# A change to a kernel

A Trainium2 kernel in raw Bass. Each change is traced through the code before it is run; then its result is given, and at the end why.

## The inputs

From the reference program:

~~~python
kernel_name = 'mk_seq_preln_d1_jaxref_r8_f6f91c'
~~~

The reference program's inputs, by name, type and shape:

~~~text
L0_attn_x: float32 [16, 256, 128]
L0_attn_Wd_q_w: float32 [128, 64]
L0_attn_Wd_q_b: float32 [64]
L0_attn_Wu_q_w: float32 [64, 128]
L0_attn_Wu_q_b: float32 [128]
L0_attn_Wq_r_w: float32 [64, 128]
L0_attn_Wq_r_b: float32 [128]
L0_attn_Wk_r_w: float32 [128, 128]
L0_attn_Wk_r_b: float32 [128]
L0_attn_Wd_kv_w: float32 [128, 64]
L0_attn_Wd_kv_b: float32 [64]
L0_attn_Wu_k_w: float32 [64, 128]
L0_attn_Wu_k_b: float32 [128]
L0_attn_Wu_v_w: float32 [64, 128]
L0_attn_Wu_v_b: float32 [128]
L0_attn_Wo_w: float32 [128, 128]
L0_attn_Wo_b: float32 [128]
L0_ffn_gate_w: float32 [128, 24]
L0_ffn_gate_b: float32 [24]
L0_ffn_w1: float32 [24, 128, 512]
L0_ffn_b1: float32 [24, 512]
L0_ffn_w2: float32 [24, 512, 128]
L0_ffn_b2: float32 [24, 128]
~~~

## The kernel

This version passes the check below. Parts that the changes do not touch are left out, as marked.

~~~python
from contextlib import ExitStack
import numpy as np
import concourse.bass as bass
from concourse import mybir
F32 = mybir.dt.float32
BF16 = mybir.dt.bfloat16
U32 = mybir.dt.uint32
I32 = mybir.dt.int32
ALU = mybir.AluOpType
ACT = mybir.ActivationFunctionType
AX = mybir.AxisListType
P = 128
NB, S, D = 16, 256, 128
H, HD = 16, 8
DQ = 64
NE, DF, TOPK = 24, 512, 2
FC = DF // P
QT = S // P
T = NB * S
NT = T // P
NG = 4
NQ = H // NG
NP = 3
QW = NG * HD
# ... lines 25 to 27 left out
REG = T + P
ROWW = D + 4
TILES = (TOPK * T + NE * (P - 1)) // P
UNROLL = 4
TILES = -(-TILES // UNROLL) * UNROLL
CHUNK = 4
PADT, PLAN = 2, 15
C_ID, C_TRI, C_ONE = 0, P, 2 * P
C_COS = 3 * P
C_SIN = C_COS + 2 * S
# ... lines 38 to 42 left out
W_D = 0
W_U = W_D + P
W_KR = W_U + 5 * P
W_O = W_KR + 2 * P
W_G = W_O + P
# ... lines 48 to 55 stand in the diff
    c = np.zeros((P, NCONST), np.float32)
    p = np.arange(P)
    c[:, C_ID:C_ID + P] = np.eye(P)
    c[:, C_TRI:C_TRI + P] = p[:, None] < p[None, :]
    c[:, C_ONE:C_ONE + P] = 1.0
    ids = np.arange(D // 2, dtype=np.float32)
    theta = (np.float32(10000.0) ** (np.float32(-2.0) * ids) / np.float32(D // 2)).astype(np.float32)
    angle = (np.arange(S, dtype=np.float32)[:, None] * theta[None, :]).astype(np.float32)
# ... lines 64 to 67 left out
    for i in range(2):
        c[:, C_COS + i * S:C_COS + (i + 1) * S] = cos
        c[:, C_SIN + i * S:C_SIN + (i + 1) * S] = sin
    c[:, C_EXP:C_EXP + NE] = np.arange(NE)
    c[:, C_BASE:C_BASE + NE] = np.arange(NE) * REG
    c[:, C_PART] = p
    c[:, C_PAD] = TOPK * T
    return c
# ... lines 76 to 82 stand in the diff
        def ps(name, shape):
            return ctx.enter_context(nc.psum_tensor(name, shape, F32))
        def sem(name):
            return ctx.enter_context(nc.semaphore(name))
        dispatched = nc.dram_tensor("dispatched", ((NE + 1) * REG, ROWW), F32, kind="Internal").ap()
        parts_out = nc.dram_tensor("parts_out", (2, NP, D * S), BF16, kind="Internal").ap()
        results = nc.dram_tensor("results", (TOPK * T, D), F32, kind="Internal").ap()
        x_all = sb("x_all", [P, NT, D])
# ... lines 91 to 109 stand in the diff
        turn1 = sb("turn1", [P, 2 * S])
        turn2 = sb("turn2", [P, 2 * S])
        qk = sb("qk", [P, 2 * S])
        rest = sb("rest", [P, 2 * S])
        qkp = sb("qkp", [P, 2, NP, S], BF16)
        vst = sb("vst", [P, QT, D])
        vm = [sb(f"vm{i}", [P, QT, NQ, NG * 2 * QW]) for i in range(2)]
        mx = [sb(f"mx{i}", [P, QT, NG]) for i in range(2)]
# ... lines 118 to 128 left out
        mv2 = sb("mv2", [P, QT, 2])
        ve2 = sb("ve2", [P, QT])
        rstd2 = sb("rstd2", [P, QT])
# ... lines 132 to 147 left out
        table = sb("table", [1, 2, P], I32)
        ends = sb("ends", [1, NE], I32)
        padt = sb("padt", [P, ROWW])
        gates = sb("gates", [P, NT, TOPK])
        gtmp = sb("gtmp", [P, 2, NT])
# ... lines 153 to 159 stand in the diff
        s2 = [ps(f"s2_{i}", [P, QT, S]) for i in range(2)]
        pv = [ps(f"pv{i}", [P, 2, S]) for i in range(2)]
        pa = ps("pa", [P, 512])
        pb = ps("pb", [P, 512])
        tps = [pa, pb]
        hps = s2
        yps = s1
        def own_columns(i, first):
            v = vm[i][:, :, :, :]
            return bass.AP(tensor=v.tensor, offset=v.offset + first,
                           ap=[v.ap[0], [NG * 2 * QW, QT * NQ], [2 * QW + HD, NG], [1, HD]])
# ... lines 171 to 178 stand in the diff
        sums_done, inv_st = sem("sums_done"), sem("inv_st")
        max_in = [sem(f"max_in{j}") for j in range(NQ)]
        part1_done, rest_done, part2_done, part3_done = sem("part1_done"), sem("rest_done"), sem("part2_done"), sem("part3_done")
        stored_parts, spread_in, neg_st = sem("stored_parts"), sem("spread_in"), sem("neg_st")
        s2_full, exp_done, pv_full, norm_st = sem("s2_full"), sem("exp_done"), sem("pv_full"), sem("norm_st")
        ln1_st, rstd1_st, xn_done, xb_done = sem("ln1_st"), sem("rstd1_st"), sem("xn_done"), sem("xb_done")
        xT_full, xT_done, ct_full, ct_done = sem("xT_full"), sem("xT_done"), sem("ct_full"), sem("ct_done")
        r1_full, r1_done, r2_full, r2_done = sem("r1_full"), sem("r1_done"), sem("r2_full"), sem("r2_done")
        turn_st, qk_full, qk_done = sem("turn_st"), sem("qk_full"), sem("qk_done")
        v_full, vst_done, v_done = sem("v_full"), sem("vst_done"), sem("v_done")
        wo_full, x2_done, ln2_st, rstd2_st, xn2_done = sem("wo_full"), sem("x2_done"), sem("ln2_st"), sem("rstd2_st"), sem("xn2_done")
# ... lines 190 to 196 stand in the diff
        tT_full, tT_done, ridx_done, w1_done = sem("tT_full"), sem("tT_done"), sem("ridx_done"), sem("w1_done")
        h_full, gelu_done, y_full, y_done = sem("h_full"), sem("gelu_done"), sem("y_full"), sem("y_done")
        back = [sem(f"back{i}") for i in range(NT // CHUNK)]
        weighed, summed, final, stored = sem("weighed"), sem("summed"), sem("final"), sem("stored")
        def wait(eng, s, value):
            if isinstance(value, int) and value <= 0:
                return
            eng.wait_ge(s, value)
        def known_count(eng, value):
            return value if isinstance(value, int) else eng.compute_val(value)
        def wait_apart(eng, s, value):
            if isinstance(value, int):
                wait(eng, s, value)
                return
            value = known_count(eng, value)
            eng.wait_ge(ld_c, 16)
            eng.wait_ge(s, value)
        def pipeline(eng, step):
            step(0, 0)
            step(1, 1)
            with eng.Fori(0, (NB - 4) // 2) as i:
                for odd in range(2):
                    step(i * 2 + (2 + odd), odd)
            for b in range(NB - 2, NB + 2):
                step(b, b % 2)
        def tile_pipeline(eng, step):
            turns = TILES // UNROLL
            for k in range(UNROLL):
                step(0, k)
            with eng.Fori(1, turns - 1) as turn:
                for k in range(UNROLL):
                    step(turn, k)
# ... lines 229 to 235 stand in the diff
                self.n = self.turn * UNROLL + self.slot
                self.pair = self.slot % 2
                self.real = not isinstance(self.n, int) or 0 <= self.n < TILES
        def expert_of(eng, tile):
            return eng.value_load(table[0:1, 0, bass.ds(tile.n, 1)], min_val=0, max_val=NE - 1)
        class Held:
            def __init__(self, b):
                known = isinstance(b, int)
                self.attend, self.lead, self.project = (not known or b + i < NB for i in range(3))
                self.route, self.send = (not known or 0 <= b - i < NB for i in (1, 2))
        def leading(b, s, q):
# ... lines 247 to 252 stand in the diff
            xv = x_in.rearrange("p (t d) -> p t d", t=NT)
            sp.dma_start(x_all[:, 0:2 * QT, :], xv[:, 0:2 * QT, :]).then_inc(ld_x0, 16)
            sp.dma_start(consts[:, :], c_in).then_inc(ld_c, 16)
            sp.dma_start(wts[:, :], w_in).then_inc(ld_w, 16)
            sp.dma_start(brow[:, :], r_in.partition_broadcast(P)).then_inc(ld_r, 16)
            sp.dma_start(x_all[:, 2 * QT:NT, :], xv[:, 2 * QT:NT, :]).then_inc(ld_x, 16)
            sp.dma_start(rows[:, :, :], rows_in.rearrange("p (t k) -> p t k", t=NT)).then_inc(ld_x, 16)
            w1v = w1_in.rearrange("p (e f) -> p e f", e=NE)
            w2v = w2_in.rearrange("p (e c d) -> p e c d", e=NE, c=FC)
            def spread_rows(m, s):
                done, read, scored = (known_count(sp, n) for n in ((m + 1), m * SPREAD, (m - 1) * H))
                stores = known_count(sp, (m + 1) * 16)
                wait(sp, part3_done, done)
# ... lines 266 to 272 left out
                for i in range(NP):
                    sp.dma_start(qrows[s][w * i:w * (i + 1), :, :],
                                 q[i][None, :].broadcast_to([NP, D * S])).then_inc(spread_in, 16)
                sp.dma_start(krows[s][0:KR, :, :],
                             k.rearrange("i f -> (i f)")[None, :].broadcast_to([NP, NP * D * S])).then_inc(spread_in, 16)
            def add_maxima(m, s, j):
                wait(sp, mt_done, m * NQ + (j + 1))
                sp.dma_start(qrows[s][KR:KR + NP, NG * j:NG * j + NG, :], mrow[j % 2][:, :]).then_inc(max_in[j], 16)
            def step(b, s):
                held = Held(b)
                for q in range(NQ):
                    if held.lead if q == NQ - 1 else held.attend:
# ... lines 285 to 297 stand in the diff
            sp.wait_ge(s2_full, NB * H)
            for e in range(0, free, 4):
# ... lines 300 to 309 stand in the diff
                t = Tile(turn, k, 0)
                if not t.real:
                    return
                first = sp.value_load(table[0:1, 1, bass.ds(t.n, 1)], min_val=0, max_val=NE * REG)
                wait(sp, tT_full, t.n - (UNROLL - 1))
                wait(sp, ridx_done, t.n - (UNROLL - 1))
                sp.dma_start(tin[t.slot][:, :], dispatched[bass.ds(first, P), :]).then_inc(tile_in[t.slot], 16)
            tile_pipeline(sp, step)
            for u in range(UNROLL):
                sp.wait_ge(tile_out[u], 16 * (TILES // UNROLL))
            sp.wait_ge(w1_done, TILES)
            rv = results.rearrange("(t p k) d -> p t (k d)", p=P, k=TOPK)
            for c in range(NT // CHUNK):
                sp.dma_start(chunk(c).rearrange("p t k d -> p t (k d)"), rv[:, c * CHUNK:(c + 1) * CHUNK, :]).then_inc(back[c], 16)
            ov = out.rearrange("p (t d) -> p t d", t=NT)
            for c in range(NT // CHUNK):
                sp.wait_ge(final, c + 1)
                sp.dma_start(ov[:, c * CHUNK:(c + 1) * CHUNK, :], x_all[:, c * CHUNK:(c + 1) * CHUNK, :]).then_inc(stored, 16)
            sp.wait_ge(stored, 16 * (NT // CHUNK))
        @block.tensor
        def _(pe):
            def pass1(m, s, h):
                if h == 0:
                    wait(pe, spread_in, (m + 1) * SPREAD)
                wait(pe, max_done, m * H + (h - 1))
                for t in range(QT):
                    mm = nc.tensor.matmul(s1[h % 2][:, t, :], qrows[s][0:KR, h, t * P:(t + 1) * P],
                                          krows[s][0:KR, h, :], start=True, stop=True)
                mm.then_inc(s1_full, 1)
# ... lines 339 to 345 left out
            def pass2(b, s, h):
                if h % NG == 0:
                    wait(pe, max_in[h // NG], (b + 1) * 16)
# ... lines 349 to 373 left out
            def rotary(b, turned, full):
                if turned:
                    wait(pe, r1_done, b + 1)
# ... lines 377 to 382 left out
            def plain(b):
                wait(pe, r2_done, b + 1)
# ... lines 385 to 418 left out
            def step(b, s):
                held = Held(b)
# ... lines 421 to 474 left out
            pe.wait_ge(ld_c, 16)
            pe.wait_ge(ld_w, 16)
            pe.wait_ge(set_v, 8)
            for m in range(2):
                x_turned(m)
# ... lines 480 to 489 stand in the diff
            pipeline(pe, step)
            pe.wait_ge(plan_st, PLAN)
            pe.wait_ge(rank_done, NB + 1)
            for i in range(2):
                mm = nc.tensor.transpose(pa[0:1, i * P:(i + 1) * P], place_[:, i:i + 1], ident)
            mm.then_inc(table_full, 1)
            pe.wait_ge(table_done, 1)
            pe.wait_ge(ld_w2, 80)
            def turn_tile(t):
                wait(pe, tile_in[t.slot], (t.turn + 1) * 16)
                wait(pe, tT_done, t.n - 1)
                nc.tensor.transpose(tps[t.pair][:, 0:P], tin[t.slot][:, 0:D], ident).then_inc(tT_full, 1)
            def hidden(t):
                wait(pe, tT_done, t.n + 1)
                wait(pe, w1_done, t.n + 1)
# ... lines 505 to 511 stand in the diff
                wait(pe, y_done, t.n - 1)
                for c in range(FC):
                    mm = nc.tensor.matmul(yps[t.pair][:, 0, 0:D], hT[t.pair][:, c, :],
                                          w2[:, bass.ds(e, 1), c, :].rearrange("p o d -> p (o d)"), start=(c == 0), stop=(c == FC - 1))
                mm.then_inc(y_full, 1)
            def tile_step(turn, k):
                after, now, before = Tile(turn, k, 1), Tile(turn, k, 0), Tile(turn, k, -1)
# ... lines 519 to 529 left out
        def _(act):
            def exponents(b, h):
                if h % NG == 0:
                    wait(act, pv_full, b * H + (h - NG))
# ... lines 534 to 556 left out
            def take_sums(b, s):
                wait(act, pv_full, (b + 1) * H)
                wait(act, norm_st, b)
                for j in range(NQ):
                    r = QW * (2 * (j % 2) + 1)
                    last = nc.scalar.copy(sums[QW * j:QW * (j + 1), :], pv[s][r:r + QW, j // 2, :])
                last.then_inc(sums_done, 1)
# ... lines 564 to 566 left out
            def step(b, s):
                held = Held(b)
# ... lines 569 to 589 left out
            act.wait_ge(ld_w, 16)
            for m in range(2):
                wait(act, vst_done, m)
                take_xT(m)
                take_ct(m)
                first_part(m)
# ... lines 596 to 601 stand in the diff
            def tile_step(turn, k):
                t = Tile(turn, k, 0)
                if not t.real:
                    return
                e = expert_of(act, t)
                wait(act, h_full, t.n + 1)
                wait(act, y_full, t.n - 1)
                for c in range(FC):
                    last = nc.scalar.activation(hT[t.pair][:, c, :], hps[t.pair][:, :, :].rearrange("p a s -> p (a s)")[:, c * P:(c + 1) * P],
                                                ACT.Gelu, bias=wts[:, bass.ds(e * FC + (W_B1 + c), 1)])
                last.then_inc(gelu_done, 1)
            tile_pipeline(act, tile_step)
        @block.vector
        def _(dve):
            def maximum(m, s, j, g):
                h = NG * j + g
                wait(dve, s1_full, m * H + (h + 1))
                nc.vector.tensor_reduce(mx[j % 2][:, :, g], s1[h % 2][:, :, :], AX.X, ALU.max).then_inc(max_done, 1)
            def split_maxima(m, s, j):
                n = m * NQ + j
                x, xp = mx[j % 2][:, :, :], mxp[j % 2]
                wait(dve, max_done, m * H + NG * (j + 1))
                wait(dve, mt_full, n - 1)
                nc.vector.tensor_copy(xp[:, :, 0, :], x).then_inc(split_st, 1)
                wait(dve, split_st, n * 3 + 1)
                nc.vector.tensor_tensor(xp[:, :, 1, :], x, xp[:, :, 0, :], ALU.subtract).then_inc(split_st, 1)
                nc.vector.tensor_tensor(mrest[:, :, :], x, xp[:, :, 0, :], ALU.subtract).then_inc(split_st, 1)
                wait(dve, split_st, n * 3 + 3)
                nc.vector.tensor_tensor(xp[:, :, 2, :], mrest[:, :, :], xp[:, :, 1, :], ALU.subtract).then_inc(split_done, 1)
            def stats(b, st, mv, done):
                for t in range(QT):
                    nc.vector.bn_stats(st[:, t, :], x_all[:, bass.ds(b * QT + t, 1), :].rearrange("p o d -> p (o d)")).then_inc(done, 1)
# ... lines 634 to 645 stand in the diff
                wait(dve, turn_st, b * 2)
                if free:
                    wait(dve, qk_done, b)
                nc.vector.tensor_tensor(turn[:, :], pb[:, :], consts[:, col:col + 2 * S], ALU.mult).then_inc(done, 1)
            def take_qk(b):
                wait(dve, qk_full, b + 1)
                wait(dve, turn_st, (b + 1) * 2)
                wait(dve, rest_done, b)
                nc.vector.tensor_tensor(qk[:, :], pb[:, :], turn1[:, :], ALU.add).then_inc(qk_done, 1)
            def take_values(b):
                wait(dve, v_full, b + 1)
                wait(dve, v_done, b)
                nc.vector.tensor_tensor(vst[:, :, :], pb[:, 0:S].rearrange("p (t d) -> p t d", t=QT),
                                        brow[:, None, R_V:R_V + P].broadcast_to([P, QT, D]), ALU.add).then_inc(vst_done, 1)
            def normalise_out(b, s):
# ... lines 661 to 664 left out
                for j in range(NQ):
                    o, r = slice(QW * j, QW * (j + 1)), 2 * QW * (j % 2)
                    last = nc.vector.tensor_tensor(outT[o, :], pv[s][r:r + QW, j // 2, :], sums[o, :], ALU.mult)
                last.then_inc(norm_st, 1)
            def take_out(b):
# ... lines 670 to 672 left out
                nc.vector.tensor_tensor(xs, pa[:, 0:S].rearrange("p (t d) -> p t d", t=QT), xs, ALU.add).then_inc(x2_done, 1)
                wait_apart(dve, x2_done, b + 1)
                stats(b, st2, mv2, ln2_st)
            def normalise_rows(b):
                wait(dve, rstd2_st, (b + 1) * 2)
                wait(dve, sent, b * (QT * TOPK * 16))
                for t in range(QT):
                    src = x_all[:, bass.ds(b * QT + t, 1), :].broadcast_to([P, TOPK, D])
                    last = nc.vector.tensor_scalar(pay[:, t, :, 0:D], src, mv2[:, t, 0:1], rstd2[:, t:t + 1],
                                                   ALU.subtract, ALU.mult)
                last.then_inc(xn2_done, 1)
            TOP = 8
            def choose(b):
                wait(dve, gate_full, b + 1)
                nc.vector.tensor_tensor(sc[:, :, :], pa[:, 0:QT * NE].rearrange("p (t e) -> p t e", t=QT),
                                        brow[:, None, R_G:R_G + NE].broadcast_to([P, QT, NE]), ALU.add).then_inc(sc_done, 1)
# ... lines 689 to 694 left out
                nc.vector.tensor_copy(top_all[:, bass.ds(b * QT, QT), :], top8[:, :, 0:TOPK]).then_inc(top_st, 1)
                wait(dve, top_st, b * TOP + 5)
                nc.vector.tensor_copy(argf[:, :, :], arg8[:, :, 0:TOPK]).then_inc(top_st, 1)
                wait(dve, top_st, b * TOP + 6)
                nc.vector.tensor_tensor(oh[:, :, :], argf[:, :, :].rearrange("p t k -> p (t k)")[:, :, None].broadcast_to([P, QT * TOPK, NE]),
                                        consts[:, None, C_EXP:C_EXP + NE].broadcast_to([P, QT * TOPK, NE]), ALU.is_equal).then_inc(top_st, 1)
# ... lines 701 to 703 left out
                nc.vector.tensor_tensor(chosen[:, :, :], ov[:, :, 0, :], ov[:, :, 1, :], ALU.add).then_inc(chosen_done, 1)
                nc.vector.engine_nop().then_inc(top_st, 1)
            POS = 3
            def place(b, s):
                wait(dve, rank_full, b + 1)
                wait(dve, rank_done, b + 1)
                nc.vector.tensor_tensor(rk[s][:, :, :], pa[:, 0:(QT + 1) * NE].rearrange("p (t e) -> p t e", e=NE),
                                        rk[1 - s][:, QT:QT + 1, :].broadcast_to([P, QT + 1, NE]), ALU.add).then_inc(rank_done, 1)
                wait(dve, rank_done, b + 2)
                nc.vector.tensor_tensor(ohrk[:, :, :].rearrange("p (t k) e -> p t k e", k=TOPK),
                                        oh[:, :, :].rearrange("p (t k) e -> p t k e", k=TOPK),
                                        rk[s][:, 0:QT, None, :].broadcast_to([P, QT, TOPK, NE]), ALU.mult).then_inc(pos_st, 1)
                wait(dve, pos_st, b * POS + 1)
                nc.vector.tensor_reduce(posf[:, :], ohrk[:, :, :], AX.X, ALU.add).then_inc(pos_st, 1)
                wait(dve, pos_st, b * POS + 2)
# ... lines 719 to 726 stand in the diff
                    if held.route and (q, g) == (3, 0):
                        normalise_rows(b - 1)
                    if held.project and (q, g) == (2, 3):
                        take_qk(b + 2)
                    if lead:
                        maximum(*leading(b, s, q), g)
                        if g == NG - 1:
                            split_maxima(*leading(b, s, q))
                    if held.project:
# ... lines 736 to 741 left out
                        elif (q, g) == (3, 0):
                            take_values(b + 2)
                    if held.send and (q, g) == (0, 3):
                        place(b - 2, s)
                    if held.route:
                        if (q, g) == (1, 0):
                            normalise_out(b - 1, 1 - s)
                        elif (q, g) == (2, 0):
# ... lines 750 to 762 stand in the diff
            nc.vector.tensor_copy(ident16[:, :], ident).then_inc(set_v, 1)
            nc.vector.tensor_copy(rk[1][:, QT, :], consts[:, C_BASE:C_BASE + NE]).then_inc(rank_done, 1)
            nc.vector.memset(pay[:, :, :, D:ROWW], 0.0).then_inc(set_v, 1)
            normalise_x(0)
            dve.wait_ge(ld_w, 16)
            for i in range(2):
                c = W_B + 1 + 3 * i
                nc.vector.tensor_scalar(biasqk[:, i, :], consts[:, C_COS:C_COS + S], wts[:, c + 1:c + 2], wts[:, c:c + 1],
                                        ALU.mult, ALU.add).then_inc(bias_st, 1)
            dve.wait_ge(bias_st, 2)
            for i in range(2):
# ... lines 774 to 804 stand in the diff
            link(nc.vector.tensor_copy(count[:, 1, :], counti[:, :]))
            link(nc.vector.tensor_tensor_scan(count[:, 2, :], consts[:, C_ONE:C_ONE + NE], count[:, 1, :], 0.0, ALU.mult, ALU.add))
            part = consts[:, C_PART:C_PART + 1]
            link(nc.vector.tensor_scalar(past[:, 0, :], count[:, 2, :], part, None, ALU.is_le))
            link(nc.vector.tensor_tensor(past[:, 1, :], past[:, 0, :], count[:, 1, :], ALU.mult))
            link(nc.vector.tensor_reduce(place_[:, 2:4], past[:, :, :], AX.X, ALU.add))
            link(nc.vector.tensor_scalar(place_[:, 0:1], place_[:, 2:3], float(NE - 1), None, ALU.min))
            link(nc.vector.tensor_tensor(place_[:, 3:4], part, place_[:, 3:4], ALU.subtract))
            link(nc.vector.tensor_scalar(place_[:, 2:3], place_[:, 2:3], float(REG), None, ALU.mult))
            link(nc.vector.scalar_tensor_tensor(place_[:, 1:2], place_[:, 3:4], float(P), place_[:, 2:3], ALU.mult, ALU.add))
            link(nc.vector.tensor_scalar(place_[:, 1:2], place_[:, 1:2], float(NE * REG), None, ALU.min))
# ... lines 816 to 824 stand in the diff
                nc.vector.tensor_copy(tT[t.pair][:, :], tps[t.pair][:, 0:P]).then_inc(tT_done, 1)
# ... lines 826 to 848 stand in the diff
            take_tile(t0)
            tile_pipeline(dve, tile_step)
            dve.wait_ge(gexp_done, 1)
            nc.vector.tensor_scalar(gtmp[:, 0, :], gtmp[:, 1, :], 1.0, None, ALU.add).then_inc(gate_st, 1)
            dve.wait_ge(gate_st, 2)
            nc.vector.reciprocal(gates[:, :, 0], gtmp[:, 0, :]).then_inc(gate_st, 1)
            dve.wait_ge(gate_st, 3)
            nc.vector.tensor_tensor(gates[:, :, 1], gtmp[:, 1, :], gates[:, :, 0], ALU.mult).then_inc(gate_st, 1)
            dve.wait_ge(gate_st, 4)
            for c in range(NT // CHUNK):
                dve.wait_ge(back[c], 16)
                y = chunk(c).rearrange("p t k d -> p (t k) d")
                g = gates[:, c * CHUNK:(c + 1) * CHUNK, :].rearrange("p t k -> p (t k)")[:, :, None]
                nc.vector.tensor_tensor(y, y, g.broadcast_to([P, CHUNK * TOPK, D]), ALU.mult).then_inc(weighed, 1)
                dve.wait_ge(weighed, c + 1)
# ... lines 864 to 874 stand in the diff
                nc.gpsimd.tensor_tensor(xs, xs, brow[:, None, R_O:R_O + D].broadcast_to([P, QT, D]), ALU.add).then_inc(xb_done, 1)
            def sum_turns(b):
                wait(pool, r1_done, b + 1)
                wait(pool, r2_done, b + 1)
                nc.gpsimd.tensor_tensor(turn1[:, :], turn1[:, :], turn2[:, :], ALU.add).then_inc(turn_st, 1)
                wait(pool, turn_st, b * 2 + 1)
                nc.gpsimd.tensor_tensor(turn1[:, :], turn1[:, :], biasqk[:, :, :].rearrange("p i s -> p (i s)"),
                                        ALU.add).then_inc(turn_st, 1)
            def leave(b):
                wait(pool, part1_done, b + 1)
                wait(pool, part3_done, b)
                nc.gpsimd.tensor_tensor(rest[:, :].rearrange("p (z s) -> p z s", z=2), qk[:, :].rearrange("p (z s) -> p z s", z=2),
                                        qkp[:, :, 0, :], ALU.subtract).then_inc(rest_done, 1)
            def third_part(b):
                wait(pool, part2_done, b + 1)
                nc.gpsimd.tensor_tensor(qkp[:, :, 2, :], rest[:, :].rearrange("p (z s) -> p z s", z=2),
                                        qkp[:, :, 1, :], ALU.subtract).then_inc(part3_done, 1)
            def give_values(b, s):
                wait(pool, vst_done, b + 1)
                wait_apart(pool, pv_full, (b - 1) * H)
                nc.gpsimd.tensor_copy(own_columns(s, 0),
                                      vst[:, :, :].rearrange("p t (j g d) -> p (t j) g d", j=NQ, g=NG)).then_inc(v_done, 1)
            def send(b, s):
                wait(pool, xn2_done, b + 1)
                nc.gpsimd.tensor_copy(pay[:, :, :, D].bitcast(U32),
                                      rows[:, bass.ds(b * QT, QT), :]).then_inc(idx_done, 1)
                wait(pool, idx_done, b + 1)
                wait_apart(pool, pos_st, (b + 1) * 3)
                for t in range(QT):
                    for k in range(TOPK):
                        n = t * TOPK + k
                        nc.gpsimd.indirect_dma_start(
                            dispatched, bass.IndirectOffsetOnAxis(ap=pos[:, n:n + 1], axis=0),
# ... lines 908 to 915 stand in the diff
                    give_values(b + 1, 1 - s)
                if held.project:
# ... lines 918 to 924 stand in the diff
            nc.gpsimd.memset(powers[:, 0, :], -0.5).then_inc(set_p, 1)
# ... lines 926 to 934 stand in the diff
            pool.wait_ge(bias_st, 4)
            for m in range(2):
                add_out_bias(m)
                sum_turns(m)
                leave(m)
# ... lines 940 to 945 stand in the diff
                t = Tile(turn, k, -1)
                if not t.real:
                    return
                wait_apart(pool, y_done, t.n + 1)
                nc.gpsimd.indirect_dma_start(results, bass.IndirectOffsetOnAxis(ap=ridx[t.slot][:, 0:1], axis=0),
                                             yo[t.slot][:, :], None, bounds_check=TOPK * T - 1,
                                             oob_is_err=False).then_inc(tile_out[t.slot], 16)
            tile_pipeline(pool, tile_step)
            for c in range(NT // CHUNK):
                pool.wait_ge(summed, c + 1)
                xs = x_all[:, c * CHUNK:(c + 1) * CHUNK, :]
                nc.gpsimd.tensor_tensor(xs, xs, chunk(c)[:, :, 0, :], ALU.add).then_inc(final, 1)
def kernel(**inputs):
# ... lines 959 to 968 left out
    upper = np.concatenate([heads(a["attn_Wu_q_w"]), heads(a["attn_Wq_r_w"]), heads(turned(a["attn_Wq_r_w"]))], 1)
    lower = np.concatenate([heads(a["attn_Wu_k_w"]), a["attn_Wu_v_w"]], 1)
    b1 = a["ffn_b1"].reshape(NE, FC, P).transpose(2, 0, 1).reshape(P, NE * FC)
    weights = np.concatenate([
        a["attn_Wd_q_w"], a["attn_Wd_kv_w"], np.pad(upper, ((0, DQ), (0, 0))), np.pad(lower, ((DQ, 0), (0, 0))),
        heads(a["attn_Wk_r_w"]), heads(turned(a["attn_Wk_r_w"])), a["attn_Wo_w"], a["ffn_gate_w"], b1,
# ... lines 975 to 984 stand in the diff
    aps = [nc.dram_tensor("in_" + k, v.shape, mybir.dt.from_np(v.dtype), kind="ExternalInput").ap() for k, v in arrays.items()]
    out = nc.dram_tensor("out", (P, NT * D), F32, kind="ExternalOutput").ap()
    build(nc, *aps, out)
    r = run_bass_kernel_spmd(nc, [{"in_" + k: v for k, v in arrays.items()}], core_ids=[0])
    got = r.results[0]["out"]
    return got.reshape(P, NT, D).transpose(1, 0, 2).reshape(NB, S, D)
~~~

## The check

Each version is built for the chip and then run in the instruction-level simulator with its race detector on. The run must end, and the outputs must be finite and agree with the reference within bounds. A version can fail by a data race, a semaphore race, a deadlock, NaN or inf, wrong values, a read of memory that it has not written, or a refusal by the build. The simulator fills memory that was never written with NaN and refuses most reads of bytes that still belong to an earlier tile.

## Change 1, to the kernel above

~~~diff
--- before.py
+++ after.py
@@ -48,8 +48,8 @@
 W_B1 = W_G + NE
 W_B = W_B1 + NE * FC
 NW = W_B + 7
-R_V, R_O, R_G, R_B2 = 0, P, 2 * P, 2 * P + NE
-NR = R_B2 + NE * D
+R_V, R_O, R_G = 0, P, 2 * P
+NR = R_G + NE
 def by_dimension():
     return np.arange(D).reshape(H, HD).T.reshape(-1)
 def shape_constants():
@@ -76,7 +76,7 @@
 def result_rows():
     p, t, k = np.ogrid[0:P, 0:NT, 0:TOPK]
     return (TOPK * (P * t + p) + k).astype(np.uint32).reshape(P, NT * TOPK)
-def build(nc, x_in, w_in, r_in, w1_in, w2_in, c_in, rows_in, out):
+def build(nc, x_in, w_in, r_in, b2_in, w1_in, w2_in, c_in, rows_in, out):
     with ExitStack() as ctx:
         def sb(name, shape, dt=F32):
             return ctx.enter_context(nc.sbuf_tensor(name, shape, dt))
@@ -91,19 +91,19 @@
         consts = sb("consts", [P, NCONST])
         wts = sb("wts", [P, NW])
         brow = sb("brow", [P, NR])
-        w1 = sb("w1", [P, NE, DF])
+        w1 = sb("w1", [P, NE, DF + D])
         w2 = sb("w2", [P, NE, FC, D])
         rows = sb("rows", [P, NT, TOPK], U32)
         top_all = sb("top_all", [P, NT, TOPK])
         tri16 = sb("tri16", [P, P], BF16)
         one16 = sb("one16", [P, P], BF16)
         ident16 = sb("ident16", [P, P], BF16)
-        powers = sb("powers", [P, 2, QT])
+        powers = sb("powers", [P, 2, NT])
         biasqk = sb("biasqk", [P, 2, S])
-        st1 = sb("st1", [P, QT, 6])
-        mv1 = sb("mv1", [P, QT, 2])
-        ve1 = sb("ve1", [P, QT])
-        rstd1 = sb("rstd1", [P, QT])
+        st1 = sb("st1", [P, NT, 6])
+        mv1 = sb("mv1", [P, NT, 2])
+        ve1 = sb("ve1", [P, NT])
+        rstd1 = sb("rstd1", [P, NT])
         xn = sb("xn", [P, QT, D])
         xnT = sb("xnT", [P, S])
         ct = sb("ct", [P, S])
@@ -153,7 +153,8 @@
         tin = [sb(f"tin{i}", [P, ROWW]) for i in range(UNROLL)]
         ridx = [sb(f"ridx{i}", [P, 1], U32) for i in range(UNROLL)]
         tT = [sb(f"tT{i}", [P, P]) for i in range(2)]
-        w1s = [sb(f"w1s{i}", [P, DF]) for i in range(2)]
+        w1s = [vm[i // 2][:, :, :, :].rearrange("p t j f -> p (t j f)")[:, i % 2 * (DF + D):(i % 2 + 1) * (DF + D)]
+               for i in range(UNROLL)]
         hT = [pr[i][:, :, 0, 0:P] for i in range(2)]
         yo = [sb(f"yo{i}", [P, D]) for i in range(UNROLL)]
         s1 = [ps(f"s1_{i}", [P, QT, S]) for i in range(2)]
@@ -171,8 +172,8 @@
         ident = consts[:, C_ID:C_ID + P]
         mturn = pa[0:NP * NG, 0:S]
         SPREAD = 16 * (NP + 1)
-        ld_x0, ld_c, ld_w, ld_x, ld_r, ld_w1, ld_w2 = (sem(n) for n in (
-            "ld_x0", "ld_c", "ld_w", "ld_x", "ld_r", "ld_w1", "ld_w2"))
+        ld_x0, ld_c, ld_w, ld_x, ld_r, ld_w1, ld_b2, ld_w2 = (sem(n) for n in (
+            "ld_x0", "ld_c", "ld_w", "ld_x", "ld_r", "ld_w1", "ld_b2", "ld_w2"))
         set_v, set_p, bias_st = sem("set_v"), sem("set_p"), sem("bias_st")
         s1_full, max_done, split_st, split_done = sem("s1_full"), sem("max_done"), sem("split_st"), sem("split_done")
         mt_full, mt_done = sem("mt_full"), sem("mt_done")
@@ -190,7 +191,7 @@
         x2T_full, x2T_done, gate_full, sc_done = sem("x2T_full"), sem("x2T_done"), sem("gate_full"), sem("sc_done")
         top_st, chosen_done, rank_full, rank_done = sem("top_st"), sem("chosen_done"), sem("rank_full"), sem("rank_done")
         pos_st, idx_done, sent = sem("pos_st"), sem("idx_done"), sem("sent")
-        plan_st, table_full, table_done, pads_out = sem("plan_st"), sem("table_full"), sem("table_done"), sem("pads_out")
+        plan_st, table_full, table_done, pads_out, ends_done = sem("plan_st"), sem("table_full"), sem("table_done"), sem("pads_out"), sem("ends_done")
         gate_st, gexp_done = sem("gate_st"), sem("gexp_done")
         tile_in = [sem(f"tile_in{i}") for i in range(UNROLL)]
         tile_out = [sem(f"tile_out{i}") for i in range(UNROLL)]
@@ -229,7 +230,8 @@
             for k in range(UNROLL + 1):
                 step(turns - 1 + k // UNROLL, k % UNROLL)
         def chunk(c):
-            return w1[:, 2 * c:2 * c + 2, :].rearrange("p a f -> p (a f)").rearrange("p (t k d) -> p t k d", t=CHUNK, k=TOPK)
+            n = CHUNK * TOPK * D
+            return w1[:, :, :].rearrange("p e f -> p (e f)")[:, c * n:(c + 1) * n].rearrange("p (t k d) -> p t k d", t=CHUNK, k=TOPK)
         class Tile:
             def __init__(self, turn, k, ahead):
                 self.turn, self.slot = turn + (k + ahead) // UNROLL, (k + ahead) % UNROLL
@@ -247,6 +249,12 @@
             return (b, s, q + 2) if q < 2 else (b + 1, 1 - s, q - 2)
         def turning(b, s, q):
             return (b, s, q + 1) if q < NQ - 1 else (b + 1, 1 - s, 0)
+        def pad(eng, first):
+            eng.wait_ge(ends_done, 1)
+            with eng.Fori(0, NE // 8) as i:
+                for k in range(4):
+                    end = eng.value_load(ends[0:1, bass.ds(i * 4 + (first + k), 1)], min_val=0, max_val=NE * REG - P)
+                    eng.dma_start(dispatched[bass.ds(end, P), :], padt[:, :]).then_inc(pads_out, 16)
         block = ctx.enter_context(nc.Block())
         @block.sync
         def _(sp):
@@ -285,13 +293,14 @@
                         add_maxima(*turning(b, s, q))
                 if not isinstance(b, int):
                     e = (b - 2) * (NE // (NB - 4))
-                    sp.dma_start(w1[:, bass.ds(e, NE // (NB - 4)), :], w1v[:, bass.ds(e, NE // (NB - 4)), :]).then_inc(ld_w1, 16)
+                    sp.dma_start(w1[:, bass.ds(e, NE // (NB - 4)), 0:DF], w1v[:, bass.ds(e, NE // (NB - 4)), :]).then_inc(ld_w1, 16)
                 if held.project:
                     spread_rows(b + 2, s)
             sp.wait_ge(neg_st, 1)
             spread_rows(0, 0)
             spread_rows(1, 1)
             add_maxima(0, 0, 0)
+            sp.dma_start(w1[:, :, DF:DF + D], b2_in.partition_broadcast(P).rearrange("p (e d) -> p e d", e=NE)).then_inc(ld_b2, 16)
             free = 2 * H * S // DF
             sp.dma_start(w2[:, free:NE, :, :], w2v[:, free:NE, :, :]).then_inc(ld_w2, 16)
             pipeline(sp, step)
@@ -300,10 +309,7 @@
                 sp.dma_start(w2[:, e:e + 4, :, :], w2v[:, e:e + 4, :, :]).then_inc(ld_w2, 16)
             sp.wait_ge(plan_st, PADT)
             sp.dma_start(dispatched[NE * REG:NE * REG + P, :], padt[:, :]).then_inc(pads_out, 16)
-            sp.wait_ge(table_done, 2)
-            with sp.Fori(0, NE) as e:
-                end = sp.value_load(ends[0:1, bass.ds(e, 1)], min_val=0, max_val=NE * REG - P)
-                sp.dma_start(dispatched[bass.ds(end, P), :], padt[:, :]).then_inc(pads_out, 16)
+            pad(sp, 0)
             sp.wait_ge(pads_out, 16 * (NE + 1))
             sp.wait_ge(sent, QT * TOPK * 16 * NB)
             def step(turn, k):
@@ -480,10 +486,11 @@
                 compress(m)
                 rotary(m, 0, r1_full)
                 rotary(m, 1, r2_full)
+                if m == 1:
+                    for h in range(NG):
+                        pass1(0, 0, h)
                 plain(m)
                 values(m)
-            for h in range(NG):
-                pass1(0, 0, h)
             turn_max(0, 0, 0)
             for h in range(NG, 2 * NG):
                 pass1(0, 0, h)
@@ -505,7 +512,7 @@
                 wait(pe, gelu_done, t.n - 1)
                 for c in range(FC):
                     mm = nc.tensor.matmul(hps[t.pair][:, :, :].rearrange("p a s -> p (a s)")[:, c * P:(c + 1) * P],
-                                          w1s[t.pair][:, c * P:(c + 1) * P], tT[t.pair][:, :], start=True, stop=True)
+                                          w1s[t.slot][:, c * P:(c + 1) * P], tT[t.pair][:, :], start=True, stop=True)
                 mm.then_inc(h_full, 1)
             def result(t, e):
                 wait(pe, gelu_done, t.n + 1)
@@ -596,6 +603,8 @@
                 second_part(m)
             take_maxima(0, 0, 0)
             pipeline(act, step)
+            act.wait_ge(plan_st, PADT)
+            pad(act, NE // 2)
             act.wait_ge(gate_st, 1)
             nc.scalar.activation(gtmp[:, 1, :], gtmp[:, 0, :], ACT.Exp).then_inc(gexp_done, 1)
             act.wait_ge(table_done, 1)
@@ -634,12 +643,19 @@
                 wait_apart(dve, done, b * 2 * QT + QT)
                 for t in range(QT):
                     nc.vector.bn_aggr(mv[:, t, :], st[:, t, :]).then_inc(done, 1)
+            def stats_x(first, last, before):
+                for t in range(first, last):
+                    nc.vector.bn_stats(st1[:, t, :], x_all[:, t, :]).then_inc(ln1_st, 1)
+                dve.wait_ge(ln1_st, before + last - first)
+                for t in range(first, last):
+                    nc.vector.bn_aggr(mv1[:, t, :], st1[:, t, :]).then_inc(ln1_st, 1)
             def normalise_x(b):
-                wait(dve, rstd1_st, (b + 1) * 2)
+                dve.wait_ge(rstd1_st, 2 if isinstance(b, int) and b < 2 else 4)
                 wait(dve, xT_full, b)
                 for t in range(QT):
                     last = nc.vector.tensor_scalar(xn[:, t, :], x_all[:, bass.ds(b * QT + t, 1), :].rearrange("p o d -> p (o d)"),
-                                                   mv1[:, t, 0:1], rstd1[:, t:t + 1], ALU.subtract, ALU.mult)
+                                                   mv1[:, bass.ds(b * QT + t, 1), 0:1].rearrange("p o d -> p (o d)"),
+                                                   rstd1[:, bass.ds(b * QT + t, 1)], ALU.subtract, ALU.mult)
                 last.then_inc(xn_done, 1)
             def take_rotary(b, full, turn, col, done, free):
                 wait(dve, full, b + 1)
@@ -719,8 +735,6 @@
                 nc.vector.tensor_copy(pos[:, :], posf[:, :]).then_inc(pos_st, 1)
             def step(b, s):
                 held = Held(b)
-                if held.project:
-                    stats(b + 2, st1, mv1, ln1_st)
                 for h in range(H):
                     q, g = divmod(h, NG)
                     lead = held.attend if q < 2 else held.lead
@@ -750,13 +764,19 @@
                             take_out(b - 1)
                         elif (q, g) == (3, 3):
                             choose(b - 1)
+            links = [0]
+            def link(ins):
+                links[0] += 1
+                ins.then_inc(plan_st, 1)
+                dve.wait_ge(plan_st, links[0])
             for i in range(2):
                 nc.vector.memset(vm[i][:, :, :, :], 0.0).then_inc(set_v, 1)
             dve.wait_ge(set_v, 2)
             for i in range(2):
                 nc.vector.memset(own_columns(i, QW), 1.0).then_inc(set_v, 1)
             dve.wait_ge(ld_x0, 16)
-            stats(0, st1, mv1, ln1_st)
+            early = 2 * QT
+            stats_x(0, early, 0)
             dve.wait_ge(ld_c, 16)
             nc.vector.tensor_copy(tri16[:, :], consts[:, C_TRI:C_TRI + P]).then_inc(set_v, 1)
             nc.vector.tensor_copy(one16[:, :], consts[:, C_ONE:C_ONE + P]).then_inc(set_v, 1)
@@ -774,31 +794,33 @@
                 c = W_B + 1 + 3 * i
                 nc.vector.scalar_tensor_tensor(biasqk[:, i, :], consts[:, C_SIN:C_SIN + S], wts[:, c + 2:c + 3],
                                                biasqk[:, i, :], ALU.mult, ALU.add).then_inc(bias_st, 1)
-            stats(1, st1, mv1, ln1_st)
+            take_rotary(0, r1_full, turn1, C_COS, r1_done, True)
+            normalise_x(1)
+            take_rotary(0, r2_full, turn2, C_SIN, r2_done, False)
+            dve.wait_ge(ld_x, 32)
+            half = (early + NT) // 2
+            stats_x(early, half, 2 * early)
+            take_qk(0)
             dve.wait_ge(ld_r, 16)
-            for m in range(2):
-                take_rotary(m, r1_full, turn1, C_COS, r1_done, True)
-                if m == 0:
-                    normalise_x(1)
-                take_rotary(m, r2_full, turn2, C_SIN, r2_done, False)
-                take_qk(m)
-                take_values(m)
-            for j in range(2):
-                for g in range(NG):
-                    maximum(0, 0, j, g)
-                split_maxima(0, 0, j)
-            dve.wait_ge(ld_x, 32)
-            pipeline(dve, step)
-            links = [0]
-            def link(ins):
-                links[0] += 1
-                ins.then_inc(plan_st, 1)
-                dve.wait_ge(plan_st, links[0])
+            take_values(0)
+            stats_x(half, NT, 2 * half)
+            take_rotary(1, r1_full, turn1, C_COS, r1_done, True)
+            take_rotary(1, r2_full, turn2, C_SIN, r2_done, False)
+            for g in range(NG):
+                maximum(0, 0, 0, g)
+            split_maxima(0, 0, 0)
+            take_qk(1)
+            take_values(1)
+            for g in range(NG):
+                maximum(0, 0, 1, g)
+            split_maxima(0, 0, 1)
             link(nc.vector.memset(padt[:, :], 0.0))
             link(nc.vector.tensor_copy(padt[:, D:D + 1].bitcast(U32), consts[:, C_PAD:C_PAD + 1]))
             assert links[0] == PADT
+            pipeline(dve, step)
             after = rk[(NB - 1) % 2][:, QT, :]
             dve.wait_ge(rank_done, NB + 1)
+            nc.vector.tensor_copy(ends[:, :], after[0:1, :]).then_inc(ends_done, 1)
             link(nc.vector.tensor_tensor(count[:, 0, :], after, consts[:, C_BASE:C_BASE + NE], ALU.subtract))
             link(nc.vector.tensor_scalar(counti[:, :], count[:, 0, :], float(P - 1), None, ALU.add))
             link(nc.vector.tensor_scalar(counti[:, :], counti[:, :], 7, None, ALU.arith_shift_right))
@@ -816,9 +838,8 @@
             assert links[0] == PLAN
             dve.wait_ge(table_full, 1)
             nc.vector.tensor_copy(table[:, :, :].rearrange("p a s -> p (a s)"), pa[0:1, 0:2 * P]).then_inc(table_done, 1)
-            nc.vector.tensor_copy(ends[:, :], after[0:1, :]).then_inc(table_done, 1)
             nc.vector.tensor_tensor(gtmp[:, 0, :], top_all[:, :, 1], top_all[:, :, 0], ALU.subtract).then_inc(gate_st, 1)
-            dve.wait_ge(table_done, 2)
+            dve.wait_ge(table_done, 1)
             def take_tile(t):
                 wait(dve, tT_full, t.n + 1)
                 wait(dve, h_full, t.n - 1)
@@ -826,23 +847,20 @@
                 wait(dve, tile_out[t.slot], t.turn * 16)
                 nc.vector.tensor_copy(ridx[t.slot][:, :], tin[t.slot][:, D:D + 1].bitcast(U32)).then_inc(ridx_done, 1)
             def take_weights(t, e):
-                wait(dve, h_full, t.n - 1)
-                nc.vector.tensor_copy(w1s[t.pair][:, :], w1[:, bass.ds(e, 1), :].rearrange("p o f -> p (o f)")).then_inc(w1_done, 1)
-            def take_result(t, e):
+                wait(dve, y_done, t.n - (UNROLL - 1))
+                nc.vector.tensor_copy(w1s[t.slot], w1[:, bass.ds(e, 1), :].rearrange("p o f -> p (o f)")).then_inc(w1_done, 1)
+            def take_result(t):
                 wait(dve, y_full, t.n + 1)
                 wait(dve, tile_out[t.slot], t.turn * 16)
-                nc.vector.tensor_tensor(yo[t.slot][:, :], yps[t.pair][:, 0, 0:D], brow[:, bass.ds(e * D + R_B2, D)], ALU.add).then_inc(y_done, 1)
+                nc.vector.tensor_tensor(yo[t.slot][:, :], yps[t.pair][:, 0, 0:D], w1s[t.slot][:, DF:DF + D], ALU.add).then_inc(y_done, 1)
             def tile_step(turn, k):
                 after, before = Tile(turn, k, 1), Tile(turn, k, -1)
                 if after.real:
-                    ea = expert_of(dve, after)
+                    take_tile(after)
+                    take_weights(after, expert_of(dve, after))
                 if before.real:
-                    eb = expert_of(dve, before)
-                if after.real:
-                    take_tile(after)
-                    take_weights(after, ea)
-                if before.real:
-                    take_result(before, eb)
+                    take_result(before)
+            dve.wait_ge(ld_b2, 16)
             dve.wait_ge(ld_w1, 16 * (NB - 4))
             t0 = Tile(0, 0, 0)
             take_weights(t0, expert_of(dve, t0))
@@ -864,11 +882,17 @@
                 nc.vector.tensor_tensor(chunk(c)[:, :, 0, :], chunk(c)[:, :, 0, :], chunk(c)[:, :, 1, :], ALU.add).then_inc(summed, 1)
         @block.gpsimd
         def _(pool):
-            def deviation(b, mv, ve, rstd, stat, done):
-                wait(pool, stat, (b + 1) * 2 * QT)
-                nc.gpsimd.tensor_tensor(ve[:, :], mv[:, :, 1], powers[:, 1, :], ALU.add).then_inc(done, 1)
-                wait(pool, done, b * 2 + 1)
-                nc.gpsimd.tensor_tensor(rstd[:, :], ve[:, :], powers[:, 0, :], ALU.pow).then_inc(done, 1)
+            def deviation(mv, ve, rstd, done, before):
+                n = ve.shape[1]
+                nc.gpsimd.tensor_tensor(ve, mv, powers[:, 1, 0:n], ALU.add).then_inc(done, 1)
+                wait(pool, done, before + 1)
+                nc.gpsimd.tensor_tensor(rstd, ve, powers[:, 0, 0:n], ALU.pow).then_inc(done, 1)
+            def deviation_rows(b):
+                wait(pool, ln2_st, (b + 1) * 2 * QT)
+                deviation(mv2[:, :, 1], ve2[:, :], rstd2[:, :], rstd2_st, b * 2)
+            def deviation_x(first, last, before):
+                pool.wait_ge(ln1_st, 2 * last)
+                deviation(mv1[:, first:last, 1], ve1[:, first:last], rstd1[:, first:last], rstd1_st, before)
             def add_out_bias(b):
                 wait(pool, xn_done, b + 1)
                 xs = x_all[:, bass.ds(b * QT, QT), :]
@@ -908,8 +932,6 @@
                             pay[:, t, k, :], None).then_inc(sent, 16)
             def step(b, s):
                 held = Held(b)
-                if held.project:
-                    deviation(b + 2, mv1, ve1, rstd1, ln1_st, rstd1_st)
                 if held.send:
                     send(b - 2, s)
                 if held.lead:
@@ -918,7 +940,7 @@
                     add_out_bias(b + 2)
                     sum_turns(b + 2)
                 if held.route:
-                    deviation(b - 1, mv2, ve2, rstd2, ln2_st, rstd2_st)
+                    deviation_rows(b - 1)
                 if held.project:
                     leave(b + 2)
                     third_part(b + 2)
@@ -926,9 +948,8 @@
             nc.gpsimd.memset(powers[:, 1, :], EPS).then_inc(set_p, 1)
             pool.wait_ge(set_p, 2)
             pool.wait_ge(set_v, 8)
-            deviation(0, mv1, ve1, rstd1, ln1_st, rstd1_st)
-            deviation(1, mv1, ve1, rstd1, ln1_st, rstd1_st)
-            pool.wait_ge(rstd1_st, 4)
+            deviation_x(0, 2 * QT, 0)
+            pool.wait_ge(rstd1_st, 2)
             nc.gpsimd.memset(spread[64:96, :, 1, :, :].rearrange("p i h s -> p i (h s)"), -1.0).then_inc(neg_st, 1)
             pool.wait_ge(neg_st, 1)
             pool.wait_ge(ld_r, 16)
@@ -940,6 +961,7 @@
                 third_part(m)
                 if m == 0:
                     give_values(0, 0)
+                    deviation_x(2 * QT, NT, 2)
             pool.wait_ge(ld_x, 32)
             pipeline(pool, step)
             def tile_step(turn, k):
@@ -975,10 +997,10 @@
         col(np.concatenate([a["attn_Wd_q_b"], a["attn_Wd_kv_b"]])),
         col(heads(a["attn_Wu_q_b"])), col(heads(a["attn_Wq_r_b"])), col(heads(turned(a["attn_Wq_r_b"]))),
         col(heads(a["attn_Wu_k_b"])), col(heads(a["attn_Wk_r_b"])), col(heads(turned(a["attn_Wk_r_b"])))], 1)
-    bias_rows = np.concatenate([a["attn_Wu_v_b"], a["attn_Wo_b"], a["ffn_gate_b"], a["ffn_b2"].reshape(-1)])
+    bias_rows = np.concatenate([a["attn_Wu_v_b"], a["attn_Wo_b"], a["ffn_gate_b"]])
     w1 = a["ffn_w1"].transpose(1, 0, 2).reshape(P, NE * DF)
     w2 = a["ffn_w2"].reshape(NE, FC, P, D).transpose(2, 0, 1, 3).reshape(P, NE * FC * D)
-    arrays = {"x": x, "weights": weights, "bias_rows": bias_rows, "w1": w1, "w2": w2,
+    arrays = {"x": x, "weights": weights, "bias_rows": bias_rows, "second_bias": a["ffn_b2"].reshape(-1), "w1": w1, "w2": w2,
               "constants": shape_constants(), "rows": result_rows()}
     arrays = {k: np.ascontiguousarray(v) for k, v in arrays.items()}
     nc = bacc.Bacc("TRN2", target_bir_lowering=False, num_devices=1)
~~~

### Trace

1. The diff, in order:
   - `R_B2` leaves `brow`. `b2_in` is added, and `w1` rows grow from 512 to 640 floats.
   - `powers`, `st1`, `mv1`, `ve1` and `rstd1` grow to NT = 32.
   - `w1s` becomes four views of `vm`.
   - Semaphores `ld_b2` and `ends_done` are added.
   - `chunk` is recomputed over the flat `w1`.
   - `pad(eng, first)` is added.
   - SP: the `w1` destination is `0:DF`, a `second_bias` DMA is added, and the block with `sp.wait_ge(table_done, 2)` and the 24-trip pad loop becomes `pad(sp, 0)`.
   - PE: pass 1 heads 0 to 3 move before `plain(1)`, and `hidden` reads `w1s[t.slot]`.
   - ACT: `pad(act, NE // 2)` is added.
   - DVE: `stats_x`, `normalise_x`, start order, `link` and pad set-up moved before the pipeline, `ends` copy moved earlier, `take_weights` and `take_result` reworked.
   - Pool: `deviation` is split.
   - Host: `bias_rows` is cut and the new array is added.

2. Space. `brow` loses 3072 floats and `w1` gains 3072. The two own `w1s` tiles (4096 bytes) go. `st1` gains 720 bytes and the other statistics less. The total shrinks, so this closes.

3. Do the `w1s` views fit `vm`? One `vm` row is 2 * 4 * 256 = 2048 floats, and the views cover 0:640 and 640:1280. They fit. Is `vm` still read by attention when tile 0 is copied in? DVE reaches `take_weights(t0)` after `dve.wait_ge(table_full, 1)`, which PE raises after its whole pipeline. The Trainium skill's TensorE page says matmuls complete in program order, so the attention reads are over. Pool's `vm` writes precede them through `v_done`.

4. Reuse of `w1s[slot]`. Tile n overwrites the slot of tile n-4 after `wait(dve, y_done, t.n - (UNROLL - 1))`. For n = 4 the value is 1, so `take_result` of tile 0 has completed; it follows `y_full`, `gelu_done` and `h_full`, so the PE read is over too. For n = 9 the value is 6, tiles 0 to 5. DVE issues it at step 3 (after n = 4), where results 0 and 1 were already issued at steps 1 and 2, so there is no cycle. The bias read in `take_result` is behind `y_full`, itself behind PE's `w1_done` wait. Closed.

5. Bias bytes in `w1[:, :, DF:DF+D]`: written by the DMA on `ld_b2`, and DVE waits 16 before the first `take_weights`. `w1` experts arrive two at a time over 12 steps, and 192 is waited for. `chunk`: 1024 floats each, eight chunks end at 8192 of 15360. SP reloads them only after `w1_done` reaches TILES. Closed.

6. Statistics. `stats_x(0, 4, 0)` ends at `ln1_st` 8; `stats_x(4, 18, 8)` waits 22 and ends at 36; `stats_x(18, 32, 36)` waits 50 and ends at 64. Pool waits 8 and then 64, and `rstd1_st` becomes 2 and then 4. `normalise_x` waits 2 for blocks 0 and 1, and 4 afterwards. Does `add_out_bias` alter a tile before its statistics? Blocks 0 and 1 touch tiles 0 to 3, whose statistics precede `xn_done`; later blocks need `rstd1_st` 4 first. `dve.wait_ge(ld_x, 32)` precedes reads of tiles 4 and up. Closed.

7. Does the start order deadlock? PE runs `rotary(1)` and then pass 1 heads 0 to 3; heads 2 and 3 need `max_done` 1 and 2. DVE finishes `take_rotary(1, ...)` and then runs the maxima, without needing `plain(1)`. Only afterwards comes `take_qk(1)`, for which PE has `r2_done` 2. `spread_in` for block 0 needs `part3_done` 1, fed by `take_qk(0)`, which is earlier. Pool's `deviation_x(4, 32, 2)` needs `ln1_st` 64, produced after `take_values(0)`; DVE's next wait, `turn_st` 2, was already met. No cycle.

8. Pads. SP takes experts 0 to 11 and ACT 12 to 23, from three trips of four. `pads_out` ends at 16 * 25 = 400, as awaited. Both engines wait `plan_st` 2 for `padt` and `ends_done` 1 for `ends`. Regions are T + P rows, so each pad stays in its own region past the last real row. `link` counts 2 before the pipeline and 13 after it, giving 15 = PLAN. Closed.

9. The removed wait. `sp.wait_ge(table_done, 2)` also sat before SP's tile loop. Which line now orders `first = sp.value_load(table[0:1, 1, bass.ds(t.n, 1)], ...)` after the write of `table`? DVE writes it with `nc.vector.tensor_copy(table[...], pa[0:1, 0:2 * P]).then_inc(table_done, 1)`, behind the 13 linked instructions and `table_full`. SP's waits on the way, following `s2_full` at NB * H, are: `plan_st` 2 (now raised before the pipeline), `ends_done` 1, `pads_out` 400, `sent`.

10. Does any of these follow the table write? `ends_done` is raised by the copy issued before the 13 linked instructions. `pads_out` comes from SP's own pads and from ACT's, and ACT issues those before its `act.wait_ge(table_done, 1)`. `sent` comes from Pool's indirect DMAs inside the pipeline, which depend on `pos_st`. None depends on `table_done`. For tile 0 the waits `tT_full` and `ridx_done` have value -3 and are skipped, and they also stand after the load. The other readers remain covered: PE, ACT and DVE each wait `table_done` 1.

11. Consequence: from `ends_done` on, two chains run unordered. SP goes through twelve pads per queue and their completion; DVE goes through 13 dependent instructions, two PE transposes and a copy. The SP read of `table` and the DVE write of it have no semaphore between them on any schedule. The Trainium skill's architecture page says engines run in parallel and synchronise only through semaphores. Should SP arrive first, it would load bytes never written, and the address of the tile load would be meaningless; if it arrives later, the pair is still unordered.

12. Weighing. The `vm` views, statistics, start order and pads close. The lost `table_done` wait on SP is certain in the code. The forecast is a data race on `table` between DVE's copy and SP's register load; a read of unwritten bytes is the second possibility, depending on timing.

Verdict before the run: it fails with a data race (chance of passing: 7 in 100).

### Result

The version failed with a data race.

~~~text
RaceCondition: Single-core race (core 0)
READ(table) without proper synchronization with prior op WRITE(table) which is DVE instruction #1118, but this READ is only synchronized with DVE instructions through #1104.
Prior Instruction I-4957 : DVE TensorCopy wait:S[table_full]>=1 out=[dt.int32@table_set:[[256, 1], [1, 256]]] in=[dt.float32@pa_set:[[512, 1], [1, 256]]]  update:S[table_done]++1
Current Instruction I-339 :  SP TensorLoad wait:S[sent]>=1024 out=[R[SP_tmp_load_table_338]] in=[dt.int32@table_set+128:[[256, 1], [1, 1]]] 
~~~

## Trying a fix

Steps 9 and 10 name this fault: I-339 is SP's register load of `table` behind `sent` at 1024, and I-4957, DVE instruction 1118, is the copy raising `table_done`. SP is ordered only through DVE 1104. It needs `table_done` at 1, once, before its tile loop.

~~~diff
--- before.py
+++ after.py
@@ -313,4 +313,5 @@
             sp.wait_ge(pads_out, 16 * (NE + 1))
             sp.wait_ge(sent, QT * TOPK * 16 * NB)
+            sp.wait_ge(table_done, 1)
             def step(turn, k):
                 t = Tile(turn, k, 0)
~~~

The new wait puts every SP load of `table` behind DVE's copy, whose single increment is all that `table_done` now gets. No cycle arises: the copy needs `table_full` and the plan, neither fed by SP's tile loop, and the pads stay ahead of the wait. PE, ACT and DVE already wait there. The remaining risk is a later fault that this race hid, in the `w1s` views or the reworked tile loop, but their counts close. Chance of passing: 86 in 100.

The patched version passed the check.

The pass confirms the cause. The patched version has not been run on a chip. The wait cures the fault and gives up nothing that the change set out to do: the pads are issued before it, and each tile load needs `table` anyway. One wait covers all later loads, since `table` is written once. A wait just before `tile_pipeline(sp, step)` would do as well.

## Why change 1 failed

The deciding rule, from the Trainium skill's architecture page, is that engines run in parallel and synchronise only through semaphores. In the passing kernel `sp.wait_ge(table_done, 2)` protected these loads as well as the read of `ends`.

By that page a chip is exposed too: if SP arrives first, it takes its row offset from bytes that this kernel has not yet written. Which side arrives first on a chip has not been tested.

The trace in hindsight. Steps 9 and 10 decided it, and they hold.

Step 4 is false in "DVE issues it at step 3 (after n = 4)", said of n = 9. The weights of tile 9 are taken at step 8, where results 0 to 6 were issued at steps 1 to 7. The wait for 6 needs results 0 to 5, so the conclusion of no cycle stands.

Step 7 is false in "DVE's next wait, `turn_st` 2". `take_rotary(1, ...)` first waits `r1_full` 2, which PE's `rotary(1, 0, r1_full)` raises, and only then `turn_st` 2. The lines of `rotary` are partly left out, but the pass of the patched version shows that the start order does not deadlock.

Step 3 relies on an ordering through `v_done` that is likely in left-out lines of PE. The patched version adds only one line, so its pass settles in the simulator the doubts over the `vm` views, statistics, start order and pads. Step 12's read of unwritten bytes was not what the run reported, and the patch excludes it.

To carry over. When a block with a wait is removed or its semaphore is split, list every later access on that engine which the wait also ordered. For each, find or add a wait, on that engine or through a chain of engines, that orders it after the access it must follow.
